# A change to a kernel

A Trainium2 kernel in Tile for eight cores. Each change is traced through the code before it is run; then its result is given, and at the end why.

## The inputs

From the reference program:

~~~python
kernel_name = 'mk_decoder_postln_d1_seqx_r4_f4fd8a'
~~~

The reference program's inputs, by name, type and shape, before any split over the cores:

~~~text
x: bfloat16 [4, 512, 512]
fside_BxS2xS2_0: bfloat16 [4, 512, 512]
ctx_1024: bfloat16 [4, 512, 256]
L0_attn_Wqkv: bfloat16 [512, 1536]
L0_attn_bqkv: bfloat16 [1536]
L0_attn_Wo: bfloat16 [512, 512]
L0_attn_bo: bfloat16 [512]
L0_ffn_gate_w: bfloat16 [16, 512]
L0_ffn_expert_bias: bfloat16 [16]
L0_ffn_w1: bfloat16 [16, 512, 352]
L0_ffn_w2: bfloat16 [16, 352, 512]
L0_ffn_w3: bfloat16 [16, 512, 352]
L0_ffn_sw1: bfloat16 [512, 704]
L0_ffn_sw2: bfloat16 [704, 512]
L0_ffn_sw3: bfloat16 [512, 704]
~~~

## The kernel

This version passes the check below.

~~~python
import numpy as np
import concourse.bass as bass
from concourse import mybir
from concourse.dve_ops import TENSOR_MUL_SAT
from concourse.masks import make_identity
BF = mybir.dt.bfloat16
F32 = mybir.dt.float32
F16 = mybir.dt.float16
OP = mybir.AluOpType
AF = mybir.ActivationFunctionType
AX = mybir.AxisListType
MAGIC = 1536.0
EPS_Q = 1e-6
FMAX = 3.4028234e38
GROUPS = [list(range(8))]
def input_shard_spec():
    b = ("core_a", "core_b")
    return {"x": (b, None, None), "fside_BxS2xS2_0": (b, None, None), "ctx_1024": (b, None, None)}
class K:
    def __init__(self, tc, ins, outs):
        self.tc, self.nc, self.ins, self.out = tc, tc.nc, ins, outs[0]
        self.n = 0
    def ps(self, shape, dt=F32, tag="ps", bufs=None):
        self.n += 1
        kw = {} if bufs is None else {"bufs": bufs}
        return self.psum.tile(shape, dt, tag=tag, name=f"ps{self.n}", **kw)
    def t(self, shape, dt, name, bufs=None, tag=None):
        self.n += 1
        kw = {} if bufs is None else {"bufs": bufs}
        return self.pool.tile(shape, dt, name=f"{name}_{self.n}", tag=tag or f"{name}_{self.n}", **kw)
    def copy(self, out, in_, eng):
        if eng == "v":
            self.nc.vector.tensor_copy(out, in_)
        else:
            self.nc.scalar.activation(out, in_, AF.Copy)
    def ag(self, o, i):
        tc = self.tc
        with tc.collective(replica_groups=GROUPS, shared_outs=[o], sems=1) as cc:
            (recv,) = cc.sems
            inc = cc.remote_dma_broadcast_einops(o, i, remote_sem=recv, repeat="R p f -> S p R f")
            cc.wait_inc(recv, 16, acquire=[o])
def kernel(tc, ins, outs):
    nc = tc.nc
    k = K(tc, ins, outs)
    V, S, G, T = nc.vector, nc.scalar, nc.gpsimd, nc.tensor
    out = outs[0]
    import ml_dtypes
    pp = np.arange(128)[:, None]
    ii = np.arange(128)[None, :]
    hm01 = np.zeros((2, 128, 2, 128), np.float32)
    hmneg = np.zeros((2, 128, 2, 128), np.float32)
    for h in range(2):
        own, oth = pp <= ii, pp <= ii + h - 1
        hm01[h] = np.stack([own, oth], 1)
        hmneg[h] = np.where(np.stack([own.T, oth.T], 1), 0.0, -30000.0)
    hm = np.stack([hm01, hmneg], 1).astype(ml_dtypes.bfloat16)
    mask_d = nc.inline_tensor(hm, name="cmask")
    cst_b = np.concatenate([np.broadcast_to(np.arange(256)[None], (128, 256)), (pp < ii)], 1)
    cstb_d = nc.inline_tensor(cst_b.astype(ml_dtypes.bfloat16), name="cstb")
    cst_f = np.concatenate([pp + 128 * np.arange(8)[None], np.broadcast_to(-2.4e-7 * np.arange(16)[None], (128, 16))], 1)
    cstf_d = nc.inline_tensor(cst_f.astype(np.float32), name="cstf")
    pid = nc.sync.partition_id()
    par = pid % 2
    order = tc.manual_schedule(engines={mybir.EngineType.PE, mybir.EngineType.SP})
    with order, tc.sbuf_pool(name="sb", bufs=1) as pool:
        k.pool = pool
        psA = tc.psum_pool(name="psA", bufs=2)
        k.psum = psA.__enter__()
        ps2 = lambda shape, dt=F32: k.ps(shape, dt, "s2", 3)
        t, ps = k.t, k.ps
        xk = t([128, 4, 512], BF, "xk", tag="xk")
        xv = ins["x"].rearrange("b (t p two) d -> (b two) p t d", two=2, p=128)
        nc.sync.dma_start(out=xk[:, 0:2, :], in_=xv[bass.ds(par, 1)].rearrange("o p t d -> p (o t) d"))
        nc.sync.dma_start(out=xk[:, 2:4, :], in_=xv[bass.ds(1 - par, 1)].rearrange("o p t d -> p (o t) d"))
        xo = xk[:, 0:2, :]
        wqkv = t([128, 4, 1536], BF, "wqkv", tag="T16")
        wq_v = ins["L0_attn_Wqkv"][:].rearrange("(c p) n -> p c n", p=128)
        for c in range(3):
            nc.sync.dma_start(out=wqkv[:, :, 512 * c : 512 * c + 512], in_=wq_v[:, :, 512 * c : 512 * c + 512])
        b12 = t([12, 128], BF, "b12")
        nc.scalar.dma_start(out=b12[:], in_=ins["L0_attn_bqkv"][:].rearrange("(c p) -> c p", p=128))
        bv = t([1, 512], BF, "bv")
        nc.scalar.dma_start(out=bv[:], in_=ins["L0_attn_bqkv"][1024:1536].rearrange("(o n) -> o n", o=1))
        bo = t([1, 512], BF, "bo")
        nc.scalar.dma_start(out=bo[:], in_=ins["L0_attn_bo"][:].rearrange("(o n) -> o n", o=1))
        mask = t([128, 2, 2, 128], BF, "mask")
        nc.sync.dma_start(out=mask[:], in_=mask_d[bass.ds(par, 1)].rearrange("o m p a n -> p (o m) a n"))
        wo = t([128, 4, 512], BF, "wo", tag="T4d")
        nc.sync.dma_start(out=wo[:], in_=ins["L0_attn_Wo"][:].rearrange("(c p) n -> p c n", p=128))
        w1q = t([128, 4, 512], BF, "w1q", tag="w1q")
        nc.sync.dma_start(out=w1q[:], in_=ins["fside_BxS2xS2_0"][0].rearrange("(c p) n -> p c n", p=128))
        w2q = t([128, 4, 256], BF, "w2q")
        nc.sync.dma_start(out=w2q[:], in_=ins["ctx_1024"][0].rearrange("(c p) n -> p c n", p=128))
        pair0 = nc.vector.partition_id() // 2 * 2
        gw = t([16, 512], BF, "gw")
        nc.scalar.dma_start(out=gw[:], in_=ins["L0_ffn_gate_w"][:])
        cstb = t([128, 384], BF, "cstb")
        nc.scalar.dma_start(out=cstb[:], in_=cstb_d[:])
        cstf = t([128, 24], F32, "cstf")
        nc.scalar.dma_start(out=cstf[:], in_=cstf_d[:])
        iota, triu, slotid = cstb[:, 0:256], cstb[:, 256:384], cstf[:, 0:8]
        eb = t([1, 16], BF, "eb")
        nc.scalar.dma_start(out=eb[:], in_=ins["L0_ffn_expert_bias"][:].rearrange("(o n) -> o n", o=1))
        SW1 = t([128, 4, 704], BF, "SW1")
        SW3 = t([128, 4, 704], BF, "SW3")
        SW2 = t([128, 6, 512], BF, "SW2")
        nc.sync.dma_start(out=SW1[:], in_=ins["L0_ffn_sw1"][:].rearrange("(c p) n -> p c n", p=128))
        nc.sync.dma_start(out=SW3[:], in_=ins["L0_ffn_sw3"][:].rearrange("(c p) n -> p c n", p=128))
        nc.sync.dma_start(out=SW2[:, 0:5, :], in_=ins["L0_ffn_sw2"][0:640, :].rearrange("(c p) n -> p c n", p=128))
        nc.sync.dma_start(out=SW2[0:64, 5, :], in_=ins["L0_ffn_sw2"][640:704, :])
        W1, W3 = {}, {}
        W2 = t([128, 8, 3, 512], BF, "W2", tag="W2")
        G.memset(W2[0:32, :, 2, :], 0.0)
        def load_w13(e, gate=None):
            W1[e] = t([128, 4, 352], BF, "W1", bufs=12, tag="W1")
            W3[e] = t([128, 4, 352], BF, "W3", bufs=12, tag="W3")
            if gate is not None:
                V.tensor_copy(W1[e][0:1, 0, 0:1], gate)
            nc.sync.dma_start(out=W1[e][:], in_=ins["L0_ffn_w1"][e].rearrange("(c p) i -> p c i", p=128))
            nc.sync.dma_start(out=W3[e][:], in_=ins["L0_ffn_w3"][e].rearrange("(c p) i -> p c i", p=128))
        def load_w2(e):
            nc.sync.dma_start(out=W2[:, e % 8, 0:2, :], in_=ins["L0_ffn_w2"][e][0:256, :].rearrange("(c p) d -> p c d", p=128))
            nc.sync.dma_start(out=W2[32:128, e % 8, 2, :], in_=ins["L0_ffn_w2"][e][256:352, :])
        def load_group(g, gate=None):
            for e in range(4 * g, 4 * g + 4):
                load_w13(e, gate if e == 4 * g else None)
                if g < 2:
                    load_w2(e)
        load_group(0)
        idb = t([128, 128], BF, "idb")
        make_identity(nc, idb[:])
        idf = t([128, 128], F32, "idf")
        make_identity(nc, idf[:])
        idh = t([128, 128], F16, "idh")
        make_identity(nc, idh[:])
        onesr = t([1, 128], BF, "onesr")
        V.memset(onesr[:], 1.0)
        onesf = t([128, 128], F32, "onesf")
        V.memset(onesf[:], 1.0)
        onesb = t([128, 128], BF, "onesb")
        G.memset(onesb[:], 1.0)
        zer = t([128, 128], BF, "zer")
        G.memset(zer[:], 0.0)
        epsln = t([128, 1], F32, "epsln")
        V.memset(epsln[:], 1e-5)
        dmy = t([1, 8], F32, "dmy")
        def act_table(i, func, after):
            S.activation(dmy[0:1, i : i + 1], after, func, scale=0.0)
        magic = t([128, 1], F32, "magic")
        V.memset(magic[:], MAGIC)
        wmx = t([128, 768], BF, "wmx", tag="xqT")
        wab = t([128, 4, 512], BF, "wab", tag="x1")
        U16 = mybir.dt.uint16
        for w_, n, lo in ((w1q, 512, 0), (w2q, 256, 512)):
            V.tensor_scalar(wab[:, :, 0:n].bitcast(U16), w_[:].bitcast(U16), 0x7FFF, None, OP.bitwise_and)
            V.tensor_tensor(wab[:, 0:2, 0:n], wab[:, 0:2, 0:n], wab[:, 2:4, 0:n], OP.max)
            V.tensor_tensor(wmx[:, lo : lo + n], wab[:, 0, 0:n], wab[:, 1, 0:n], OP.max)
        wz = t([128, 512], BF, "wz", tag="wr")
        V.memset(wz[:], 0.0)
        def warm(n, rhs=None, lhsT=None, bank=None):
            if n == 0:
                return
            rhs = wz[:] if rhs is None else rhs
            p_ = k.ps([128, 512], F32, "wm", 1) if bank is None else bank
            for _ in range(n):
                T.matmul(p_[:, 0 : rhs.free_size()], lhsT=idb[:] if lhsT is None else lhsT, rhs=rhs, start=True, stop=True)
        warm(9, lhsT=wz[:, 0:128], bank=ps([128, 512]))
        bT = t([128, 12], F32, "bT")
        p_ = ps([128, 12], BF)
        T.transpose(p_[:], b12[:], idb[0:12, 0:12])
        V.tensor_copy(bT[:], p_[:])
        xT = t([128, 4, 512], BF, "xT", tag="T4b")
        for jj in range(2):
            for c2 in range(2):
                p_ = ps([128, 2, 2, 128], BF)
                for ci in range(2):
                    for j in range(2):
                        c = 2 * c2 + ci
                        T.transpose(p_[:, ci, j, :], xk[:, 2 * jj + j, 128 * c : 128 * c + 128], idb[:])
                k.copy(xT[:, 2 * c2 : 2 * c2 + 2, 256 * jj : 256 * jj + 256], p_[:].rearrange("p c j n -> p c (j n)"), "v" if c2 else "s")
        qT = t([128, 4, 256], BF, "qT", tag="hq0")
        kT = t([128, 4, 512], BF, "kT", tag="T4c")
        va = t([128, 4, 16, 33], BF, "va", tag="T7")
        V.memset(va[:, :, :, 32:33], 1.0)
        sc_q = 1.0 / float(np.sqrt(32.0))
        def qk_proj(c):
            p_ = ps([128, 256])
            for d in range(4):
                T.matmul(p_[:], lhsT=wqkv[:, d, 128 * c : 128 * c + 128], rhs=xT[:, d, 0:256], start=d == 0, stop=d == 3)
            V.tensor_scalar(qT[:, c, :], p_[:], bT[:, c : c + 1], sc_q, OP.add, OP.mult)
            p_ = ps([128, 512])
            for d in range(4):
                T.matmul(p_[:], lhsT=wqkv[:, d, 512 + 128 * c : 512 + 128 * c + 128], rhs=xT[:, d, :], start=d == 0, stop=d == 3)
            if c % 2:
                V.tensor_scalar(kT[:, c, :], p_[:], bT[:, 4 + c : 5 + c], None, OP.add)
            else:
                S.activation(kT[:, c, :], p_[:], AF.Identity, bias=bT[:, 4 + c : 5 + c])
        def v_proj(j):
            p_ = ps([128, 512])
            for d in range(4):
                T.matmul(p_[:], lhsT=xT[:, d, 128 * j : 128 * j + 128], rhs=wqkv[:, d, 1024:1536], start=d == 0, stop=False)
            T.matmul(p_[:], lhsT=onesr[:], rhs=bv[:], start=False, stop=True)
            V.tensor_copy(va[:, j, :, 0:32], p_[:].rearrange("p (h n) -> p h n", h=16))
        ao = t([128, 2, 16, 32], BF, "ao", tag="ao")
        rl = t([128, 2, 16], F32, "rl")
        m01 = mask[:, 0]
        pts = {}
        def scores(c, cc):
            for rp in range(2):
                s_ = ps2([128, 2, 512])
                for ri in range(2):
                    r = 32 * (2 * rp + ri)
                    for a in range(2):
                        T.matmul(s_[:, ri, 256 * a : 256 * a + 256], lhsT=kT[r : r + 32, c, 256 * a : 256 * a + 128], rhs=qT[r : r + 32, c, :], start=True, stop=True)
                pt = t([128, 2, 2, 2, 128], BF, "pt1", bufs=3 if c == 2 else 4, tag="y" if c == 2 else "pt1")
                S.activation(pt[:].rearrange("p r a b n -> p r (a b n)"), s_[:], AF.Exp)
                V.tensor_tensor(pt[:, :, :, 0, :], pt[:, :, :, 0, :], m01.unsqueeze(1).to_broadcast([128, 2, 2, 128]), OP.mult)
                pts[(c, rp)] = pt
        def late(cp):
            for rp in range(2):
                s_ = ps2([128, 2, 2, 2, 128])
                for ri in range(2):
                    r = 32 * (2 * rp + ri)
                    for ci in range(2):
                        for a in range(2):
                            c = 2 * cp + ci
                            T.matmul(s_[:, ri, ci, a, :], lhsT=kT[r : r + 32, c, 256 * a + 128 : 256 * a + 256], rhs=qT[r : r + 32, c, 128:256], start=True, stop=True)
                pt = t([128, 2, 2, 2, 128], BF, "pt2", bufs=3, tag="pt2")
                S.activation(pt[:].rearrange("p r c a n -> p (r c a n)"), s_[:].rearrange("p r c a n -> p (r c a n)"), AF.Exp)
                v = pt[:].rearrange("p r c a n -> p (r c) a n")
                V.tensor_tensor(v, v, m01.unsqueeze(1).to_broadcast([128, 4, 2, 128]), OP.mult)
                pts[("l", cp, rp)] = pt
        def av(cp, fill=0):
            for tt in range(2):
                if fill:
                    warm(fill, bank=ps([128, 512]))
                o_ = ps([128, 8, 33])
                for hh in range(8):
                    ci, rr = hh // 4, hh % 4
                    h = 8 * cp + hh
                    p1, p2 = pts[(2 * cp + ci, rr // 2)], pts[("l", cp, rr // 2)]
                    blocks = [(p1[:, rr % 2, a, tt, :], va[:, 2 * a, h, :]) for a in range(2)]
                    if tt:
                        blocks += [(p2[:, rr % 2, ci, a, :], va[:, 2 * a + 1, h, :]) for a in range(2)]
                    for i, (l_, r_) in enumerate(blocks):
                        T.matmul(o_[:, hh, :], lhsT=l_, rhs=r_, start=i == 0, stop=i == len(blocks) - 1)
                rv_ = rl[:, tt, 8 * cp : 8 * cp + 8]
                V.reciprocal(rv_, o_[:, :, 32])
                V.tensor_tensor(ao[:, tt, 8 * cp : 8 * cp + 8, :], o_[:, :, 0:32], rv_.unsqueeze(2).to_broadcast([128, 8, 32]), OP.mult)
        qk_proj(0)
        qk_proj(1)
        scores(0, 0)
        scores(1, 0)
        v_proj(0)
        v_proj(2)
        late(0)
        v_proj(1)
        v_proj(3)
        qk_proj(2)
        scores(2, 1)
        qk_proj(3)
        scores(3, 1)
        av(0)
        late(1)
        aoT = t([128, 4, 256], BF, "aoT", tag="aoT")
        def ao_flip(c2):
            p_ = ps([128, 2, 2, 128], BF)
            for ci in range(2):
                for j in range(2):
                    T.transpose(p_[:, ci, j, :], ao[:, j].rearrange("p h n -> p (h n)")[:, 128 * (2 * c2 + ci) : 128 * (2 * c2 + ci) + 128], idb[:])
            k.copy(aoT[:, 2 * c2 : 2 * c2 + 2, :], p_[:].rearrange("p c j n -> p c (j n)"), "v")
        ao_flip(0)
        av(1, 3)
        warm(3, bank=ps([128, 512]))
        def attention_true_max():
            for tt in range(2):
                nj = 2 * (tt + 1)
                for h in range(16):
                    c, r = h // 4, 32 * (h % 4)
                    s_ = ps([128, nj, 128])
                    n = 0
                    for jb in range(tt + 1):
                        for a in range(2):
                            T.matmul(s_[:, n, :], lhsT=qT[r : r + 32, c, 128 * tt : 128 * tt + 128], rhs=kT[r : r + 32, c, 256 * a + 128 * jb : 256 * a + 128 * jb + 128], start=True, stop=True)
                            n += 1
                    sm = t([128, 4, 128], F32, "sm", bufs=4, tag="pt1")
                    if tt:
                        V.tensor_copy(sm[:, 0:2, :], s_[:, 0:2, :])
                    V.tensor_tensor(sm[:, nj - 2 : nj, :], s_[:, nj - 2 : nj, :], mask[:, 1], OP.add)
                    nm = t([128, 1], F32, "nm", bufs=2, tag="nm")
                    V.tensor_reduce(nm[:], sm[:, 0:nj, :], AX.XY, OP.max, negate=True)
                    pe = t([128, 4, 128], BF, "pe", bufs=4, tag="pt1")
                    S.activation(pe[:, 0:nj, :], sm[:, 0:nj, :], AF.Exp, bias=nm[:])
                    pt_ = ps([128, 4, 128], BF)
                    for j in range(nj):
                        T.transpose(pt_[:, j, :], pe[:, j, :], idb[:])
                    pt = t([128, 4, 128], BF, "ptf", bufs=3, tag="pt2")
                    V.tensor_copy(pt[:, 0:nj, :], pt_[:, 0:nj, :])
                    o_ = ps([128, 33])
                    for j in range(nj):
                        T.matmul(o_[:], lhsT=pt[:, j, :], rhs=va[:, 2 * (j % 2) + j // 2, h, :], start=j == 0, stop=j == nj - 1)
                    rs = t([128, 1], F32, "rs", bufs=2, tag="rs")
                    V.reciprocal(rs[:], o_[:, 32:33])
                    V.tensor_scalar(ao[:, tt, h, :], o_[:, 0:32], rs[:], None, OP.mult)
        psA.__exit__(None, None, None)
        psB = tc.psum_pool(name="psB", bufs=7)
        k.psum = psB.__enter__()
        flag = t([1, 1], mybir.dt.int32, "flag")
        act_table(0, AF.Sqrt, pts[("l", 1, 1)][0:1, 0, 0, 0, 0:1])
        def layernorm(src, dst, tagn):
            for i in range(2):
                st = t([128, 6], F32, "lnst", bufs=2, tag="lnst")
                mv = t([128, 2], F32, "lnmv", bufs=2, tag="lnmv")
                sd = t([128, 1], F32, "lnsd", bufs=2, tag="lnsd")
                rstd = t([128, 1], F32, "lnr", bufs=2, tag="lnr")
                V.bn_stats(st[:], src[i])
                V.bn_aggr(mv[:], st[:])
                S.activation(sd[:], mv[:, 1:2], AF.Sqrt, bias=epsln[:])
                V.reciprocal(rstd[:], sd[:])
                if i == 0:
                    nmr = t([128, 1], F32, "lnm", bufs=2, tag="lnm")
                    V.scalar_tensor_tensor(nmr[:], mv[:, 0:1], -1.0, rstd[:], OP.mult, OP.mult)
                    S.activation(dst[i], src[i], AF.Identity, bias=nmr[:], scale=rstd[:])
                else:
                    V.tensor_scalar(dst[i], src[i], mv[:, 0:1], rstd[:], OP.subtract, OP.mult)
        def amax_tok(src, nch, dst, cols):
            for i in range(2):
                p_ = ps([128, nch, 128])
                for c in range(nch):
                    T.transpose(p_[:, c, :], src[i][:, 128 * c : 128 * c + 128], idf[:])
                V.tensor_reduce(cols[:, i, :], p_[:], AX.X, OP.max, apply_absolute_value=True)
            V.tensor_tensor(dst, cols[:, 0, :], cols[:, 1, :], OP.max)
        cols1 = t([128, 2, 4], F32, "cols1")
        x1 = t([128, 2, 512], F32, "x1", tag="x1")
        send1 = t([128, 4], F32, "send1")
        def post_attn(early=lambda: None):
            pp_ = [ps([128, 512]) for _ in range(2)]
            for tt in range(2):
                T.matmul(pp_[tt][:], lhsT=idb[:], rhs=xo[:, tt, :], start=True, stop=False)
                T.matmul(pp_[tt][:], lhsT=onesr[:], rhs=bo[:], start=False, stop=False)
            early()
            st = t([128, 2, 6], F32, "pst", bufs=2, tag="pst")
            mv = t([128, 2, 2], F32, "pmv", bufs=2, tag="pmv")
            sd = t([128, 2, 2], F32, "psd", bufs=2, tag="psd")
            nmr = t([128, 1], F32, "lnm", bufs=2, tag="lnm")
            for tt in range(2):
                for c in range(4):
                    T.matmul(pp_[tt][:], lhsT=aoT[:, c, 128 * tt : 128 * tt + 128], rhs=wo[:, c, :], start=False, stop=c == 3)
                V.bn_stats(st[:, tt, :], pp_[tt][:])
                V.bn_aggr(mv[:, tt, :], st[:, tt, :])
                S.activation(sd[:, tt, 0:1], mv[:, tt, 1:2], AF.Sqrt, bias=epsln[:])
                if tt == 0:
                    V.reciprocal(sd[:, 0, 1:2], sd[:, 0, 0:1])
                    V.scalar_tensor_tensor(nmr[:], mv[:, 0, 0:1], -1.0, sd[:, 0, 1:2], OP.mult, OP.mult)
                    S.activation(x1[:, 0, :], pp_[0][:], AF.Identity, bias=nmr[:], scale=sd[:, 0, 1:2])
            V.reciprocal(sd[:, 1, 1:2], sd[:, 1, 0:1])
            V.tensor_scalar(x1[:, 1, :], pp_[1][:], mv[:, 1, 0:1], sd[:, 1, 1:2], OP.subtract, OP.mult)
            amax_tok([x1[:, 0, :], x1[:, 1, :]], 4, send1[:], cols1)
        rwi = t([128, 6], F32, "rwi")
        def early():
            p_ = ps([128, 6, 128], BF)
            for c in range(6):
                T.transpose(p_[:, c, :], wmx[:, 128 * c : 128 * c + 128], idb[:])
            V.tensor_reduce(rwi[:], p_[:], AX.X, OP.max, apply_absolute_value=True)
            ok = t([128, 32], F32, "ok")
            okc = t([128, 1], F32, "okc")
            rlf = rl[:].rearrange("p a h -> p (a h)")
            V.tensor_scalar(ok[:], rlf, 1e20, None, OP.is_lt)
            V.scalar_tensor_tensor(ok[:], rlf, 1e-30, ok[:], OP.is_gt, OP.mult)
            V.tensor_reduce(okc[:], ok[:], AX.X, OP.add)
            okc_.append(okc)
        okc_ = []
        with tc.manual_schedule(engines={mybir.EngineType.DVE, mybir.EngineType.Activation}):
            ao_flip(1)
            post_attn(early)
        rw1, rw2 = rwi[:, 0:4], rwi[:, 4:6]
        okp = ps([1, 1])
        T.matmul(okp[:], lhsT=okc_[0][:], rhs=onesf[:, 0:1], start=True, stop=True)
        V.tensor_scalar(flag[:], okp[:], 4095.5, None, OP.is_lt)
        V.tensor_scalar(rwi[:], rwi[:], EPS_Q, None, OP.max)
        V.reciprocal(rwi[:], rwi[:])
        bad = nc.values_load(flag[0:1, 0:1], engines=[mybir.EngineType.PE, mybir.EngineType.DVE, mybir.EngineType.Activation, mybir.EngineType.Pool, mybir.EngineType.SP], min_val=0, max_val=1)
        with tc.If(bad > 0, preferred_fallthrough_block=False):
            attention_true_max()
            ao_flip(0)
            ao_flip(1)
            post_attn()
        def bcast_row(col, n, eng, tagn="dg"):
            p_ = ps([128, n, 128])
            dg = t([128, 4, 128], F32, tagn, bufs=1, tag=tagn)
            for c in range(0, n, 2):
                if eng is V:
                    V.tensor_tensor(dg[:, c : c + 2, :], idf[:].unsqueeze(1).to_broadcast([128, 2, 128]), col[:, c : c + 2].unsqueeze(2).to_broadcast([128, 2, 128]), OP.mult)
                else:
                    for i in range(c, c + 2):
                        S.activation(dg[:, i, :], idf[:], AF.Copy, scale=col[:, i : i + 1])
                T.matmul(p_[:, c : c + 2, :], lhsT=onesf[:], rhs=dg[:, c : c + 2, :], start=True, stop=True)
            return p_[:].rearrange("p a b -> p (a b)")
        def smooth_quant(xs_in, wq, rw, nd, tagn, send, gate_group, post=None):
            nch = nd // 128
            allm = t([128, 8, nch], F32, f"allm{tagn}")
            k.ag(allm[:], send[:])
            ax = t([128, nch], F32, f"ax{tagn}")
            V.tensor_tensor(ax[:], allm[:, bass.ds(pair0, 1), :].rearrange("p o c -> p (o c)"), allm[:, bass.ds(pair0 + 1, 1), :].rearrange("p o c -> p (o c)"), OP.max)
            raw = t([128, nch], F32, f"raw{tagn}")
            V.scalar_tensor_tensor(raw[:], ax[:], EPS_Q, rw, OP.max, OP.mult)
            sv = t([128, nch], F32, f"sv{tagn}")
            S.activation(sv[:], raw[:], AF.Sqrt)
            V.tensor_scalar(sv[:], sv[:], EPS_Q, None, OP.max)
            rv = t([128, nch], F32, f"rv{tagn}")
            V.reciprocal(rv[:], sv[:])
            s_row = bcast_row(sv, nch, V)
            r_row = bcast_row(rv, nch, S, "dg2")
            load_group(gate_group, allm[0:1, 0, 0:1])
            scales = t([128, 6], F32, f"scl{tagn}")
            xqT = t([128, nch, 2, 128], BF, f"xqT{tagn}", tag="xqT")
            wqT = t([128, nch, 4, 128], BF, f"wqT{tagn}", tag="xk")
            def quant(src, row, idx, dstT, i, feng, nwarm):
                y = t([128, nd], F32, "y", bufs=3, tag="y")
                V.tensor_tensor(y[:], src, row, OP.mult)
                mx = t([128, 1], F32, f"mx{tagn}", bufs=3, tag=f"mx{tagn}")
                V.tensor_reduce(mx[:], y[:], AX.X, OP.max, apply_absolute_value=True)
                V.tensor_scalar(scales[:, idx : idx + 1], mx[:], EPS_Q, 1.0 / 127.0, OP.max, OP.mult)
                inv = t([128, 1], F32, f"inv{tagn}", bufs=3, tag=f"inv{tagn}")
                V.reciprocal(inv[:], scales[:, idx : idx + 1])
                q = t([128, nd], F16, "q", bufs=3, tag="q")
                S.activation(q[:], y[:], AF.Identity, bias=magic[:], scale=inv[:])
                p_ = ps([128, nch, 128], F16)
                for c in range(nch):
                    T.transpose(p_[:, c, :], q[:, 128 * c : 128 * c + 128], idh[:])
                if feng is S:
                    S.activation(dstT[:, :, i, :], p_[:], AF.Copy, bias=-MAGIC)
                else:
                    feng.tensor_scalar(dstT[:, :, i, :], p_[:], -MAGIC, None, OP.add)
                warm(nwarm, q[:], idh[:])
                return q
            for i in range(4):
                quant(wq[:, i, :], s_row, 2 + i, wqT, i, S, 2)
            quant(xs_in[0], r_row, 0, xqT, 0, S, 2)
            q = quant(xs_in[1], r_row, 1, xqT, 1, S, 0)
            if tagn == "1":
                act_table(1, AF.Silu, q[0:1, 0:1])
            wrow = bcast_row(scales[:, 2:6], 4, V)
            wr = t([128, 512], F32, "wr", tag="wr")
            S.activation(wr[:], wrow, AF.Copy)
            hs = []
            if post is not None:
                post(None, None)
            for i in range(2):
                p_ = ps([128, 512])
                for c in range(nch):
                    T.matmul(p_[:], lhsT=xqT[:, c, i, :], rhs=wqT[:, c].rearrange("p a b -> p (a b)"), start=c == 0, stop=c == nch - 1)
                h_ = t([128, 512], F32, f"hq{i}", tag=f"hq{i}")
                V.scalar_tensor_tensor(h_[:], p_[:], scales[:, i : i + 1], wr[:], OP.mult, OP.mult)
                hs.append(h_)
                if post is not None:
                    post(i, h_)
            return hs
        h1 = smooth_quant([x1[:, 0, :], x1[:, 1, :]], w1q, rw1, 512, "1", send1, 1)
        a = t([128, 2, 256], F32, "a", tag="aoT")
        for i in range(2):
            sg = t([128, 256], F32, "sg", bufs=2, tag="sg")
            S.activation(sg[:], h1[i][:, 0:256], AF.Silu)
            V.tensor_tensor(a[:, i, :], sg[:], h1[i][:, 256:512], OP.mult)
        act_table(2, AF.Sqrt, sg[0:1, 0:1])
        send2 = t([128, 2], F32, "send2")
        cols2 = t([128, 2, 2], F32, "cols2")
        amax_tok([a[:, 0, :], a[:, 1, :]], 2, send2[:], cols2)
        gwT = t([128, 4, 16], BF, "gwT")
        p_ = ps([128, 4, 16], BF)
        for c in range(4):
            T.transpose(p_[:, c, :], gw[:, 128 * c : 128 * c + 128], idb[0:16, 0:16])
        V.tensor_copy(gwT[:], p_[:])
        ebr = t([128, 16], F32, "ebr")
        p_ = ps([128, 16])
        T.matmul(p_[:], lhsT=onesr[:], rhs=eb[:], start=True, stop=True)
        V.tensor_tensor(ebr[:], p_[:], cstf[:, 8:24], OP.add)
        x2p = t([128, 2, 512], F32, "x2p", tag="T4b")
        x2 = t([128, 2, 512], F32, "x2", tag="T4d")
        x2T = t([128, 4, 256], BF, "x2T", tag="w1q")
        x2L = t([128, 4, 256], BF, "x2L", tag="T4c")
        gm = t([128, 2, 8], F32, "gm")
        V.memset(gm[:], -1e30)
        offB = t([128, 17], F32, "offB")
        V.memset(offB[:, 16:17], 1e9)
        order2 = tc.manual_schedule(engines={mybir.EngineType.DVE, mybir.EngineType.Activation})
        ln2 = {}
        def flip(src, dst, j, eng):
            p_ = ps([128, 4, 128], BF)
            for c in range(4):
                T.transpose(p_[:, c, :], src[:, j, 128 * c : 128 * c + 128], idb[:])
            k.copy(dst[:, :, 128 * j : 128 * j + 128], p_[:], eng)
        def post2(i, h_):
            if i is None:
                order2.__enter__()
                return
            if i == 1:
                ln2["xh"] = xh = t([128, 2, 512], BF, "xh", tag="hq0")
                mv, sd, rstd = ln2[0]
                V.reciprocal(rstd[:], sd[:])
                nmr = t([128, 1], F32, "lnm", bufs=2, tag="lnm")
                V.scalar_tensor_tensor(nmr[:], mv[:, 0:1], -1.0, rstd[:], OP.mult, OP.mult)
                S.activation(x2[:, 0, :], x2p[:, 0, :], AF.Identity, bias=nmr[:], scale=rstd[:])
                S.activation(xh[:, 0, :], x2[:, 0, :], AF.Copy)
            st = t([128, 6], F32, "lnst", bufs=2, tag="lnst")
            mv = t([128, 2], F32, "lnmv", bufs=2, tag="lnmv")
            sd = t([128, 1], F32, "lnsd", bufs=2, tag="lnsd")
            rstd = t([128, 1], F32, "lnr", bufs=2, tag="lnr")
            V.tensor_tensor(x2p[:, i, :], h_[:], x1[:, i, :], OP.add)
            V.bn_stats(st[:], x2p[:, i, :])
            V.bn_aggr(mv[:], st[:])
            S.activation(sd[:], mv[:, 1:2], AF.Sqrt, bias=epsln[:])
            ln2[i] = (mv, sd, rstd)
            if i == 1:
                ln2["xl"] = xl = t([128, 2, 512], BF, "xl", tag="hq1")
                V.tensor_tensor(xl[:, 0, :], x2[:, 0, :], xh[:, 0, :], OP.subtract)
                V.reciprocal(rstd[:], sd[:])
                V.tensor_scalar(x2[:, 1, :], x2p[:, 1, :], mv[:, 0:1], rstd[:], OP.subtract, OP.mult)
                S.activation(xh[:, 1, :], x2[:, 1, :], AF.Copy)
                act_table(3, AF.Sigmoid, xh[0:1, 1, 0:1])
        smooth_quant([a[:, 0, :], a[:, 1, :]], w2q, rw2, 256, "2", send2, 2, post2)
        xh, xl = ln2["xh"], ln2["xl"]
        flip(xh, x2T, 0, "v")
        flip(xl, x2L, 0, "v")
        V.tensor_tensor(xl[:, 1, :], x2[:, 1, :], xh[:, 1, :], OP.subtract)
        flip(xh, x2T, 1, "v")
        flip(xl, x2L, 1, "v")
        lg = ps([128, 2, 16])
        for j in range(2):
            for n, src in enumerate((x2T, x2L)):
                for c in range(4):
                    T.matmul(lg[:, j, :], lhsT=src[:, c, 128 * j : 128 * j + 128], rhs=gwT[:, c, :], start=n == 0 and c == 0, stop=n == 1 and c == 3)
        sc = t([128, 2, 16], F32, "sc")
        S.activation(sc[:], lg[:], AF.Sigmoid)
        act_table(4, AF.Silu, sc[0:1, 0, 0:1])
        scb = t([128, 2, 16], F32, "scb")
        V.tensor_tensor(scb[:], sc[:], ebr[:].unsqueeze(1).to_broadcast([128, 2, 16]), OP.add)
        V.tensor_reduce(gm[:, :, 0:4], scb[:].rearrange("p t (g e) -> p t g e", g=4), AX.X, OP.max)
        top = t([128, 2, 8], F32, "top")
        gsel = t([128, 2, 4], F32, "gsel")
        msk = t([128, 2, 16], F32, "msk")
        top4 = t([128, 2, 8], F32, "top4")
        for j in range(2):
            V.max(top[:, j, :], gm[:, j, :])
            V.tensor_scalar(gsel[:, j, :], gm[:, j, 0:4], top[:, j, 1:2], 1.0, OP.is_ge, OP.subtract)
        V.scalar_tensor_tensor(
            msk[:].rearrange("p t (g e) -> p (t g) e", g=4),
            gsel[:].rearrange("p t g -> p (t g)").unsqueeze(2).to_broadcast([128, 8, 4]),
            1e30,
            scb[:].rearrange("p t (g e) -> p (t g) e", g=4),
            OP.mult,
            OP.add,
        )
        selb = t([128, 2, 32], BF, "selb")
        nsel = t([128, 2, 16], F32, "nsel")
        for j in range(2):
            V.max(top4[:, j, :], msk[:, j, :])
            V.tensor_scalar(selb[:, j, 0:16], msk[:, j, :], top4[:, j, 3:4], None, OP.is_ge)
        ci = t([128, 2, 16], F32, "ci")
        for j in range(2):
            V.tensor_tensor_scan(ci[:, j, :], onesf[:, 0:16], selb[:, j, 0:16], 0.0, OP.mult, OP.add)
        V.tensor_tensor(selb[:, :, 16:32], ci[:], selb[:, :, 0:16], OP.subtract)
        V.tensor_scalar(nsel[:], selb[:, :, 0:16], -1000.0, 1000.0, OP.mult, OP.add)
        U = [ps([128, 2, 256]) for _ in range(3)] + [k.ps([128, 2, 256], F32, "wm", 1)]
        Y = [ps([128, 2, 256]) for _ in range(2)]
        flat = lambda b: b[:].rearrange("p a b -> p (a b)")
        nu = [0]
        def next_u():
            nu[0] += 1
            return U[(nu[0] - 1) % 4]
        def up_shared(c):
            n = 128 if c < 5 else 64
            u = next_u()
            for m, w in ((0, SW1), (1, SW3)):
                for d in range(4):
                    T.matmul(u[0:n, m, :], lhsT=w[:, d, 128 * c : 128 * c + n], rhs=x2T[:, d, :], start=d == 0, stop=d == 3)
            h_ = t([128, 256], BF, "hc", bufs=3, tag="pt2")
            sg = t([128, 256], BF, "sgc", bufs=3, tag="q")
            S.activation(sg[0:n], u[0:n, 0, :], AF.Silu)
            return h_[0:n], u[0:n, 1, :], sg[0:n], c
        def mul_shared(h_, u, sg, c):
            V.tensor_tensor(h_, u, sg, OP.mult)
        def down_shared(h_, u, sg, c):
            n = 128 if c < 5 else 64
            for j in range(2):
                T.matmul(flat(Y[j]), lhsT=h_[:, 128 * j : 128 * j + 128], rhs=SW2[0:n, c, :], start=c == 0, stop=c == 5)
        sh = [up_shared(0), up_shared(1)]
        mul_shared(*sh[0])
        cp = ps([128, 64])
        T.matmul(cp[:, 0:16], lhsT=triu, rhs=selb[:, 0, 0:16], start=True, stop=True)
        T.matmul(cp[:, 16:32], lhsT=onesb[:], rhs=selb[:, 0, 0:16], start=True, stop=False)
        T.matmul(cp[:, 16:32], lhsT=triu, rhs=selb[:, 1, 0:16], start=False, stop=True)
        for j in range(2):
            T.matmul(cp[:, 32:64], lhsT=onesb[:], rhs=selb[:, j, :], start=j == 0, stop=j == 1)
        I32 = mybir.dt.int32
        offi = t([1, 16], I32, "offi")
        cnti = t([1, 16], I32, "cnti")
        rk = t([128, 2, 16], F32, "rk")
        V.tensor_scalar(offi[:], cp[0:1, 48:64], 1024.0, None, OP.min)
        V.tensor_tensor(rk[:], cp[:, 0:32].rearrange("p (j e) -> p j e", j=2), nsel[:], OP.add)
        ET = mybir.EngineType
        why = "clamped when it is computed"
        _, offs = nc.values_load_multi_w_load_instructions(offi[0:1, 1:16], engines=[ET.DVE, ET.Activation, ET.Pool], min_val=0, max_val=1024, skip_runtime_bounds_check_because=why)
        win = lambda e: slice(0, 256) if e == 0 else bass.ds(offs[e - 1], 256)
        V.tensor_scalar(cnti[:], cp[0:1, 32:48], 1.0, 256.0, OP.max, OP.min)
        V.tensor_copy(offB[:, 0:16], cp[:, 48:64])
        P = [t([128, 1280], BF, "P0", tag="T4c"), t([128, 1280], BF, "P1", tag="xk")]
        todo = list(range(16))
        def build_P(n):
            for _ in range(min(n, len(todo))):
                e = todo.pop(0)
                for j in range(2):
                    V.tensor_scalar(P[j][:, win(e)], iota, rk[:, j, e : e + 1], None, OP.is_equal)
        build_P(2)
        mul_shared(*sh[1])
        for c in range(2, 6):
            down_shared(*sh[c - 2])
            sh.append(up_shared(c))
            build_P(4)
            mul_shared(*sh[c])
        _, cnts = nc.values_load_multi_w_load_instructions(cnti[0:1, :], engines=[ET.PE, ET.DVE], min_val=1, max_val=256, skip_runtime_bounds_check_because=why)
        sr = [T.shape_register(e) for e in range(16)]
        sv = [V.shape_register(e) for e in range(16)]
        for e in range(0, 16, 4):
            T.move_shape(sr[e : e + 4], [[(1, cnts[e + i])] for i in range(4)])
        for c in (4, 5):
            down_shared(*sh[c])
        zb = t([128, 2, 512], BF, "zb", tag="aoT")
        for j in range(2):
            S.activation(zb[:, j, :], flat(Y[j]), AF.Copy)
        xg = t([128, 4, 1280], BF, "xg", tag="T16")
        G.memset(xg[:, :, 1024:1280], 0.0)
        xge = {0: xg[:, :, 0:256]}
        yT = [t([128, 2, 1280], BF, "yTa", tag="T4b"), t([128, 2, 1280], BF, "yTb", tag="T4d")]
        wslot = t([128, 8], F32, "wslot")
        PT = t([128, 8, 256], BF, "PT", tag="x1")
        def gather(half, d):
            u = next_u()
            for j in range(2):
                T.matmul(flat(u), lhsT=xh[:, j, 128 * d : 128 * d + 128], rhs=P[j][:, 512 * half : 512 * half + 512], start=j == 0, stop=j == 1)
            k.copy(xg[:, d, 512 * half : 512 * half + 512], flat(u), "v" if d % 2 else "s")
        def slot_weights():
            sel = t([128, 2, 16], F32, "sel")
            V.tensor_tensor(sel[:], selb[:, :, 0:16], sc[:], OP.mult)
            wsum = t([128, 2], F32, "wsum")
            V.tensor_reduce(wsum[:], sel[:], AX.X, OP.add)
            V.reciprocal(wsum[:], wsum[:])
            cwb = t([128, 2, 16], BF, "cwb")
            V.tensor_tensor(cwb[:], sel[:], wsum[:].unsqueeze(2).to_broadcast([128, 2, 16]), OP.mult)
            wp = ps([128, 8, 16])
            for s in range(8):
                for j in range(2):
                    T.matmul(wp[:, s, :], lhsT=P[j][:, 128 * s : 128 * s + 128], rhs=cwb[:, j, :], start=j == 0, stop=j == 1)
            ge = t([128, 8, 17], F32, "ge")
            V.tensor_tensor(ge[:], slotid.unsqueeze(2).to_broadcast([128, 8, 17]), offB[:].unsqueeze(1).to_broadcast([128, 8, 17]), OP.is_ge)
            V.tensor_tensor(ge[:, :, 0:16], ge[:, :, 0:16], ge[:, :, 1:17], OP.subtract)
            V.tensor_tensor(ge[:, :, 0:16], ge[:, :, 0:16], wp[:], OP.mult)
            V.tensor_reduce(wslot[:], ge[:, :, 0:16], AX.X, OP.add)
        def flip_P(s0):
            p_ = ps([128, 4, 256], BF)
            for s in range(4):
                for j in range(2):
                    T.transpose(p_[:, s, 128 * j : 128 * j + 128], P[j][:, 128 * (s0 + s) : 128 * (s0 + s) + 128], idb[:])
            k.copy(PT[:, s0 : s0 + 4, :], p_[:], "v")
        def fetch(e):
            if 0 < e < 16:
                x_ = t([128, 4, 256], BF, "xge", bufs=3, tag="y")
                (V if e < 3 else G).tensor_copy(x_[:], xg[:, :, win(e)])
                xge[e] = x_[:]
        def up(e, c, h_):
            u = next_u()
            lo = (0, 128, 224)[c]
            for m, w in ((0, W1[e]), (1, W3[e])):
                for d in range(4):
                    T.matmul(u[:, m, :].shape_from_register(sr[e]), lhsT=w[:, d, lo : lo + 128], rhs=xge[e][:, d, :].shape_from_register(sr[e]), start=d == 0, stop=d == 3)
            sg = t([128, 256], BF, "sgc", bufs=3, tag="q")
            S.activation(sg[:], u[:, 0, :], AF.Silu)
            V.custom_op(TENSOR_MUL_SAT, out=h_[:, c, :].shape_from_register(sv[e]), in0=u[:, 1, :].shape_from_register(sv[e]), in1=sg[:].shape_from_register(sv[e]), s0=FMAX, s1=-FMAX)
        def down(e, c, h_):
            for d in range(4):
                T.matmul(Y[2 * (e % 2) + d // 2][:, d % 2, :].shape_from_register(sr[e]), lhsT=W2[:, e % 8, c, 128 * d : 128 * d + 128], rhs=h_[:, c, :].shape_from_register(sr[e]), start=c == 0 and d % 2 == 0, stop=c == 2 and d % 2 == 1)
            if c < 2:
                return
            for i in range(2):
                k.copy(yT[i][:, :, win(e)], Y[2 * (e % 2) + i][:], "v" if i or e % 4 == 3 else "s")
            if e < 8:
                load_w2(e + 8)
            if e < 4:
                load_w13(e + 12)
        pend = []
        def step(e, c, h_):
            up(e, c, h_)
            pend.append((e, c, h_))
            if len(pend) > 3:
                down(*pend.pop(0))
        he = lambda: t([128, 3, 256], BF, "he", bufs=3, tag="pt2")
        for d in range(4):
            gather(0, d)
        for e in range(0, 16, 4):
            V.move_shape(sv[e : e + 4], [[(1, cnts[e + i])] for i in range(4)])
        h_ = he()
        step(0, 0, h_)
        gather(1, 0)
        gather(1, 1)
        step(0, 1, h_)
        gather(1, 2)
        gather(1, 3)
        step(0, 2, h_)
        fetch(1)
        flip_P(0)
        fetch(2)
        flip_P(4)
        slot_weights()
        Y += [ps([128, 2, 256]) for _ in range(2)]
        for b in (2, 3):
            T.matmul(flat(Y[b]), lhsT=zer[:], rhs=xh[:, 0, :], start=True, stop=True)
        fetch(3)
        for e in range(1, 16):
            h_ = he()
            for c in range(3):
                step(e, c, h_)
            fetch(e + 3)
        yps = [flat(U[0]), flat(U[1])]
        for j in range(2):
            for n, src in enumerate((xh, xl, zb)):
                T.matmul(yps[j], lhsT=idb[:], rhs=src[:, j, :], start=n == 0, stop=False)
        while pend:
            down(*pend.pop(0))
        warm(4, xh[:, 0, :], idb[:], flat(U[2]))
        U[2:] = []
        Y.clear()
        def combine(s, yb):
            for j in range(2):
                T.matmul(yps[j], lhsT=PT[:, s, 128 * j : 128 * j + 128], rhs=yb, start=False, stop=s == 7)
        for s in range(8):
            p_ = ps([128, 4, 128], BF)
            for d in range(4):
                T.transpose(p_[:, d, :], yT[d // 2][:, d % 2, 128 * s : 128 * s + 128], idb[:])
            if s % 2 == 0:
                yb = t([128, 2, 512], BF, "yb", bufs=4, tag="pt1")
            dst, src = yb[:, s % 2, :], p_[:].rearrange("p c n -> p (c n)")
            if s in (1, 3, 5):
                S.activation(dst, src, AF.Copy, scale=wslot[:, s : s + 1])
            else:
                V.tensor_scalar(dst, src, wslot[:, s : s + 1], None, OP.mult)
            if s == 5:
                act_table(5, AF.Sqrt, dst[0:1, 0:1])
            pend.append((s, dst))
            if len(pend) > 2:
                combine(*pend.pop(0))
        while pend:
            combine(*pend.pop(0))
        xf = t([128, 2, 512], BF, "xf", tag="ao")
        layernorm(yps, [xf[:, 0, :], xf[:, 1, :]], "3")
        order2.__exit__(None, None, None)
        ya = t([128, 8, 1024], BF, "ya", tag="W2")
        k.ag(ya[:], xf[:].rearrange("p t d -> p (t d)"))
        ov = out.rearrange("b (t p two) d -> b two p t d", two=2, p=128)
        for r in range(8):
            [nc.sync, nc.scalar][r % 2].dma_start(out=ov[r // 2][r % 2], in_=ya[:, r, :].rearrange("p (t d) -> p t d", t=2))
        psB.__exit__(None, None, None)
~~~

## The check

Each version is built for the chip and then run in the instruction-level simulator with its race detector on. The run must end, and the outputs must be finite and agree with the reference within bounds. A version can fail by a data race, a semaphore race, a deadlock, NaN or inf, wrong values, a read of memory that it has not written, or a refusal by the build. The simulator fills memory that was never written with NaN and refuses most reads of bytes that still belong to an earlier tile. Tile gives a tile its slot at its first write; tiles of one tag take their slots in the order in which the code first writes them, while other ready work may be reordered; a deadlock over slots is found when the kernel is built. The race detector takes semaphore waits and drains, with what follows from them, as order. Queue order serves between TensorE's matmuls and transposes, except in the row-tile case below; on another engine it does not order a compute instruction's write after an earlier compute instruction's read, whatever the distance. It also counts as data races, when nothing orders them, two engines on one PSUM bank and 32-partition quadrant, reads included; two matmuls from different row tiles of one tiling mode into one bank and quadrant; and two Pool instructions in which different Q7 cores both read or both write the same 16 partitions, the cores being counted from each operand's start partition. A wait on an engine's compute instruction covers its earlier compute instructions. Most reads of SBUF or PSUM bytes last written under another tensor's name are refused, padding included.

## Change 1, to the kernel above

~~~diff
--- before.py
+++ after.py
@@ -148,13 +148,6 @@
             S.activation(dmy[0:1, i : i + 1], after, func, scale=0.0)
         magic = t([128, 1], F32, "magic")
         V.memset(magic[:], MAGIC)
-        wmx = t([128, 768], BF, "wmx", tag="xqT")
-        wab = t([128, 4, 512], BF, "wab", tag="x1")
-        U16 = mybir.dt.uint16
-        for w_, n, lo in ((w1q, 512, 0), (w2q, 256, 512)):
-            V.tensor_scalar(wab[:, :, 0:n].bitcast(U16), w_[:].bitcast(U16), 0x7FFF, None, OP.bitwise_and)
-            V.tensor_tensor(wab[:, 0:2, 0:n], wab[:, 0:2, 0:n], wab[:, 2:4, 0:n], OP.max)
-            V.tensor_tensor(wmx[:, lo : lo + n], wab[:, 0, 0:n], wab[:, 1, 0:n], OP.max)
         wz = t([128, 512], BF, "wz", tag="wr")
         V.memset(wz[:], 0.0)
         def warm(n, rhs=None, lhsT=None, bank=None):
@@ -254,6 +247,13 @@
         v_proj(0)
         v_proj(2)
         late(0)
+        wmx = [t([128, 512], BF, "wmxa", tag="xqT"), t([128, 256], BF, "wmxb")]
+        wab = t([128, 4, 512], BF, "wab", tag="x1")
+        U16 = mybir.dt.uint16
+        for i, (w_, n) in enumerate(((w1q, 512), (w2q, 256))):
+            V.tensor_scalar(wab[:, :, 0:n].bitcast(U16), w_[:].bitcast(U16), 0x7FFF, None, OP.bitwise_and)
+            V.tensor_tensor(wab[:, 0:2, 0:n], wab[:, 0:2, 0:n], wab[:, 2:4, 0:n], OP.max)
+            V.tensor_tensor(wmx[i][:], wab[:, 0, 0:n], wab[:, 1, 0:n], OP.max)
         v_proj(1)
         v_proj(3)
         qk_proj(2)
@@ -333,17 +333,15 @@
         cols1 = t([128, 2, 4], F32, "cols1")
         x1 = t([128, 2, 512], F32, "x1", tag="x1")
         send1 = t([128, 4], F32, "send1")
-        def post_attn(early=lambda: None):
+        def post_attn(mid=lambda: None):
             pp_ = [ps([128, 512]) for _ in range(2)]
-            for tt in range(2):
-                T.matmul(pp_[tt][:], lhsT=idb[:], rhs=xo[:, tt, :], start=True, stop=False)
-                T.matmul(pp_[tt][:], lhsT=onesr[:], rhs=bo[:], start=False, stop=False)
-            early()
             st = t([128, 2, 6], F32, "pst", bufs=2, tag="pst")
             mv = t([128, 2, 2], F32, "pmv", bufs=2, tag="pmv")
             sd = t([128, 2, 2], F32, "psd", bufs=2, tag="psd")
             nmr = t([128, 1], F32, "lnm", bufs=2, tag="lnm")
             for tt in range(2):
+                T.matmul(pp_[tt][:], lhsT=idb[:], rhs=xo[:, tt, :], start=True, stop=False)
+                T.matmul(pp_[tt][:], lhsT=onesr[:], rhs=bo[:], start=False, stop=False)
                 for c in range(4):
                     T.matmul(pp_[tt][:], lhsT=aoT[:, c, 128 * tt : 128 * tt + 128], rhs=wo[:, c, :], start=False, stop=c == 3)
                 V.bn_stats(st[:, tt, :], pp_[tt][:])
@@ -353,15 +351,17 @@
                     V.reciprocal(sd[:, 0, 1:2], sd[:, 0, 0:1])
                     V.scalar_tensor_tensor(nmr[:], mv[:, 0, 0:1], -1.0, sd[:, 0, 1:2], OP.mult, OP.mult)
                     S.activation(x1[:, 0, :], pp_[0][:], AF.Identity, bias=nmr[:], scale=sd[:, 0, 1:2])
+                    mid()
             V.reciprocal(sd[:, 1, 1:2], sd[:, 1, 0:1])
             V.tensor_scalar(x1[:, 1, :], pp_[1][:], mv[:, 1, 0:1], sd[:, 1, 1:2], OP.subtract, OP.mult)
             amax_tok([x1[:, 0, :], x1[:, 1, :]], 4, send1[:], cols1)
         rwi = t([128, 6], F32, "rwi")
+        def w_max(i, lo, hi):
+            p_ = ps([128, hi - lo, 128], BF)
+            for c in range(hi - lo):
+                T.transpose(p_[:, c, :], wmx[i][:, 128 * c : 128 * c + 128], idb[:])
+            V.tensor_reduce(rwi[:, lo:hi], p_[:], AX.X, OP.max, apply_absolute_value=True)
         def early():
-            p_ = ps([128, 6, 128], BF)
-            for c in range(6):
-                T.transpose(p_[:, c, :], wmx[:, 128 * c : 128 * c + 128], idb[:])
-            V.tensor_reduce(rwi[:], p_[:], AX.X, OP.max, apply_absolute_value=True)
             ok = t([128, 32], F32, "ok")
             okc = t([128, 1], F32, "okc")
             rlf = rl[:].rearrange("p a h -> p (a h)")
@@ -372,13 +372,16 @@
         okc_ = []
         with tc.manual_schedule(engines={mybir.EngineType.DVE, mybir.EngineType.Activation}):
             ao_flip(1)
-            post_attn(early)
+            early()
+            post_attn(lambda: w_max(0, 0, 4))
         rw1, rw2 = rwi[:, 0:4], rwi[:, 4:6]
         okp = ps([1, 1])
         T.matmul(okp[:], lhsT=okc_[0][:], rhs=onesf[:, 0:1], start=True, stop=True)
         V.tensor_scalar(flag[:], okp[:], 4095.5, None, OP.is_lt)
-        V.tensor_scalar(rwi[:], rwi[:], EPS_Q, None, OP.max)
-        V.reciprocal(rwi[:], rwi[:])
+        def w_inv(lo, hi):
+            V.tensor_scalar(rwi[:, lo:hi], rwi[:, lo:hi], EPS_Q, None, OP.max)
+            V.reciprocal(rwi[:, lo:hi], rwi[:, lo:hi])
+        w_inv(0, 4)
         bad = nc.values_load(flag[0:1, 0:1], engines=[mybir.EngineType.PE, mybir.EngineType.DVE, mybir.EngineType.Activation, mybir.EngineType.Pool, mybir.EngineType.SP], min_val=0, max_val=1)
         with tc.If(bad > 0, preferred_fallthrough_block=False):
             attention_true_max()
@@ -466,6 +469,8 @@
         send2 = t([128, 2], F32, "send2")
         cols2 = t([128, 2, 2], F32, "cols2")
         amax_tok([a[:, 0, :], a[:, 1, :]], 2, send2[:], cols2)
+        w_max(1, 4, 6)
+        w_inv(4, 6)
         gwT = t([128, 4, 16], BF, "gwT")
         p_ = ps([128, 4, 16], BF)
         for c in range(4):
~~~

### Trace

1. The hunks, in order.
   - Setup: removes the `wmx` [128,768] (tag "xqT") and `wab` (tag "x1") block from before `wz`.
   - After `late(0)`: the block returns with `wmx` as a list. It holds "wmxa" [128,512] in tag "xqT" and "wmxb" [128,256] under its own new tag.
   - `post_attn`: the parameter becomes `mid`. The residual and bias matmuls move into the `tt` loop, and `mid()` runs after the tt=0 activation.
   - `w_max(i, lo, hi)`: new function. It uses one PSUM tile of tag "ps" and writes columns lo:hi of `rwi`. `early` keeps only the `rl` test.
   - Manual DVE/Activation section: `early()` runs before `post_attn(lambda: w_max(0, 0, 4))`. `w_inv(0, 4)` replaces the whole-width clamp and reciprocal.
   - After the `amax_tok` of `a`: `w_max(1, 4, 6)` and `w_inv(4, 6)` are added.

2. Names. `wmx`, `U16` and `wab` have no use between the old and the new place: `warm` and the projections use `wz`, `idb`, `wqkv` and `xT`. `w_max` is defined before the lambda that calls it and is called after `wmx` exists. The kernel-level loop variable `i` is new, but `act_table`, `up` and `quant` take `i` as a parameter or bind it themselves. The dropped kernel-level `lo` is bound locally in `up` and is a parameter of `w_max` and `w_inv`. No name is left undefined.

3. Shapes.
   - i=0, n=512: `wab[:, :, 0:512].bitcast(U16)` matches `w1q` [128,4,512]. The fold takes chunks 0:2 against 2:4, then chunk 0 against chunk 1 into `wmx[0][:]`, 512 wide.
   - i=1, n=256: the destination is `wmx[1][:]`, 256 wide.
   - `w_max(0,0,4)`: c=0..3 read columns 0..511 of `wmxa`, and `p_` is [128,4,128] BF, 1024 B of a 2048 B bank. The reduce gives [128,4] into `rwi[:,0:4]`.
   - `w_max(1,4,6)`: c=0,1 read columns 0..255 of `wmxb`, giving [128,2] into `rwi[:,4:6]`.
   - The old code put chunks 0..3 and 4..5 in those same columns. The values are unchanged and every read is in bounds.

4. Are the transposes legal? Their operands are bf16 in SBUF, with `idb` bf16 and a bf16 PSUM output. The Trainium skill's PSUM page says a transpose of 2-byte elements writes pairs as whole words. With unit step and runs of 128, every pair is aligned. The later read is on VectorE with one PSUM tensor input, which that page allows in any dtype. The output `rwi` is fp32 in SBUF. Legal.

5. Who writes `rwi` before each read?
   - `rw1 = rwi[:, 0:4]` is read by `V.scalar_tensor_tensor(raw[:], ax[:], EPS_Q, rw, OP.max, OP.mult)` in the first `smooth_quant`. `w_max(0,0,4)` and `w_inv(0,4)` precede it in trace order.
   - Columns 4:6 are not touched by `w_inv(0, 4)`, so nothing unwritten is read there.
   - `rw2` is first read in the second `smooth_quant`, called well below `w_inv(4, 6)`.
   - Tile records these read-after-write and write-after-write relations, including the in-place max and reciprocal, and places the waits. Closed.

6. Does the conditional repeat lose anything? Inside `tc.If`, `post_attn()` uses the default `mid=lambda: None`, so `rwi` is not rewritten and keeps its inverted columns 0:4. Both branches leave the same `rwi`. `wmxb` is written before the block and read after it on both paths. Closed.

7. Accumulation groups. In the loop, tt=0 on `pp_[0]` runs `start=True` with `idb`/`xo`, then the bias with `start=False`, then four `aoT` products, the last with `stop=c == 3`. `mid` then transposes into its own tile. After that tt=1 opens `pp_[1]` with `start=True`. The PSUM page says a transpose clears its bank's bits. `pp_[0]` is complete by then, `pp_[1]` has not begun, and each live tile has its own bank. Neither sum loses its bits.

8. PSUM slots. psB has seven "ps" slots and PE keeps code order. First writes run: `ao_flip(1)`, `pp_[0]`, `w_max`, `pp_[1]`, amax tile 0, amax tile 1, `okp`. That is seven tiles, so none waits for a slot. The later `w_max(1)` tile is released by its own reduce, which depends on nothing after it. The two rows `s_row` and `r_row` held in the second `smooth_quant` come afterwards. No slot cycle follows.

9. SBUF slots. Tag "x1" (bufs=1) is first written by `wab`, then `x1`, then `PT`. `x1` waits for the last read of `wab`, which is the i=1 max into `wmx[1]`. That max needs only the `w2q` DMA and earlier DVE work. Tag "xqT" goes `wmxa`, `xqT1`, `xqT2`. `xqT1` waits for the transposes of `w_max(0)`, which PE issues during `post_attn`, far earlier. Had `wmxb` shared "xqT", its late read would have held `xqT1`, but its tag is its own.

10. Does the manual order deadlock? DVE in the section runs the `ao_flip(1)` copy, the `ok` tests, tt=0 `bn_stats` to `scalar_tensor_tensor`, the `rwi` reduce, then tt=1. PE runs the flip, tt=0 matmuls, `wmxa` transposes, tt=1 matmuls, amax transposes. Each DVE entry needs only PE entries that precede its successors. The reduce needs the `wmxa` transposes, which need DVE max operations traced before the section. Activation does the tt=0 square root and `x1[:, 0, :]`, and `mid` adds nothing there. `early()` reads only `rl`, finished by `av(1, 3)`. No cycle.

11. Races. The `bitwise_and` at i=1 rewrites `wab[:, :, 0:256]` after the i=0 max read it. DVE queue order alone would not serve, but Tile tracks write-after-read on the tile. PE writing `w_max`'s bank while DVE reads `pp_[0]` touches different banks. PE refilling a slot after an engine's read is ordered by the tile release. No semaphore is written by hand here.

12. Space. `wmxa` is 1024 B in "xqT", whose largest tile is `xqT1` at 2048 B, so that tag is unchanged. `wmxb` adds 512 B. In bytes per partition:
   - W1 and W3 67584, W2 24576, SW1 to SW3 17408, T16 12288;
   - pt1 8192, y and pt2 12288, T4b and T4d 10240, T7 4224;
   - xk, w1q, x1 and T4c 16384, q 3072, dg, dg2 and sg 6144;
   - xqT, wr, hq0, hq1, ao, aoT and w2q 14336;
   - `b12`, `bv`, `bo`, mask, gw, cstb, cstf and eb 5248, constants 2304, rl 128, small tiles about 4450.

   The sum is about 208870, or about 209380 with `wmxb`, against roughly 208 KiB = 212992. About 3.6 KB remain.

13. Weighing. No fault was found. The riskiest new access is the late read of `wmxb` with the late write of `rwi[:, 4:6]`. It is closed by `t([128, 256], BF, "wmxb")` having its own slot and by `w_inv(4, 6)` preceding the second `smooth_quant`. The remaining doubt is SBUF margin and slot scheduling that the printed lines cannot fully show. The forecast is a pass.

Verdict before the run: it passes the check (chance of passing: 88 in 100).

### Result

The version passed the check.

## Why change 1 passed

A near version deadlocked:

~~~text
concourse.bass_interp.DeadlockException: Deadlock detected!
Tile xqT1_399_1519 (needed by I-1607, InstActivation from kernel.py::435) is waiting for a slot of tag 'xqT' of pool 'sb' (bufs=1); all of that tag's slots are held by wmx_68_337.
If the tiles on a line above must be live at the same time, raise bufs= for their tag or give some of them another tag.
Core 0, ins I-1636, InstMatmult from kernel.py::455 deadlocked waiting for instruction I-1607, InstActivation from kernel.py::435 to complete in instruction I-1636
Core 0, ins I-1637, InstMatmult from kernel.py::455 deadlocked waiting for instruction I-1607, InstActivation from kernel.py::435 to complete in instruction I-1637
[cut]
~~~

From that version to this one:

~~~diff
--- before.py
+++ after.py
@@ -248,11 +248,11 @@
         v_proj(2)
         late(0)
-        wmx = t([128, 768], BF, "wmx", tag="xqT")
+        wmx = [t([128, 512], BF, "wmxa", tag="xqT"), t([128, 256], BF, "wmxb")]
         wab = t([128, 4, 512], BF, "wab", tag="x1")
         U16 = mybir.dt.uint16
-        for w_, n, lo in ((w1q, 512, 0), (w2q, 256, 512)):
+        for i, (w_, n) in enumerate(((w1q, 512), (w2q, 256))):
             V.tensor_scalar(wab[:, :, 0:n].bitcast(U16), w_[:].bitcast(U16), 0x7FFF, None, OP.bitwise_and)
             V.tensor_tensor(wab[:, 0:2, 0:n], wab[:, 0:2, 0:n], wab[:, 2:4, 0:n], OP.max)
-            V.tensor_tensor(wmx[:, lo : lo + n], wab[:, 0, 0:n], wab[:, 1, 0:n], OP.max)
+            V.tensor_tensor(wmx[i][:], wab[:, 0, 0:n], wab[:, 1, 0:n], OP.max)
         v_proj(1)
         v_proj(3)
@@ -357,8 +357,8 @@
             amax_tok([x1[:, 0, :], x1[:, 1, :]], 4, send1[:], cols1)
         rwi = t([128, 6], F32, "rwi")
-        def w_max(lo, hi):
+        def w_max(i, lo, hi):
             p_ = ps([128, hi - lo, 128], BF)
-            for c in range(lo, hi):
-                T.transpose(p_[:, c - lo, :], wmx[:, 128 * c : 128 * c + 128], idb[:])
+            for c in range(hi - lo):
+                T.transpose(p_[:, c, :], wmx[i][:, 128 * c : 128 * c + 128], idb[:])
             V.tensor_reduce(rwi[:, lo:hi], p_[:], AX.X, OP.max, apply_absolute_value=True)
         def early():
@@ -374,5 +374,5 @@
             ao_flip(1)
             early()
-            post_attn(lambda: w_max(0, 4))
+            post_attn(lambda: w_max(0, 0, 4))
         rw1, rw2 = rwi[:, 0:4], rwi[:, 4:6]
         okp = ps([1, 1])
@@ -470,5 +470,5 @@
         cols2 = t([128, 2, 2], F32, "cols2")
         amax_tok([a[:, 0, :], a[:, 1, :]], 2, send2[:], cols2)
-        w_max(4, 6)
+        w_max(1, 4, 6)
         w_inv(4, 6)
         gwT = t([128, 4, 16], BF, "gwT")
~~~

The easiest place to break is the slot of tag "xqT", with `bufs=1`, because change 1 moves part of the weight-maximum read far down the code. `w_max(1, 4, 6)` now transposes after the first `smooth_quant`. The PE is under `tc.manual_schedule`, so those transposes stay behind that call's matmuls, which need `xqT1`.

In the near version one `wmx` [128,768] in "xqT" served both reads. Its message says `xqT1_399_1519`, needed by I-1607, waits for a slot held by `wmx_68_337`, and matmuls I-1636 and I-1637 wait for I-1607. The printed code gives the rest of the cycle: `wmx` is freed only after the `w_max(4, 6)` transposes, which stand behind those matmuls on the PE.

The message fits the rule that Tile releases a tile only after all its accesses: a tile keeps its slot until its last reader is done.

Here `wmx = [t([128, 512], BF, "wmxa", tag="xqT"), t([128, 256], BF, "wmxb")]` gives the late-read part its own tag. `wmxa` is last read in `w_max(0, 0, 4)`, inside `post_attn` and before `xqT1`. In the kernel before the change, all six transposes stood in `early`, also ahead of `xqT1`, so one tile sufficed.

Columns agree: `rwi[:, 4:6]` is filled and inverted before `rw2` is read.

The trace in hindsight. Step 9 decided it: `wmxa` is freed early, and "its tag is its own" for `wmxb`; it also foresaw that sharing "xqT" would hold `xqT1`, as the near run shows.

Step 2 is false in "The kernel-level loop variable `i` is new". `kernel` already has `for i in range(2):` around `a[:, i, :]`, which rebinds `i` before its use there, so the outcome is untouched. The same step is also wrong to list `up` among the functions that take or bind `i`: `up` does not use `i` at all, which changes nothing either.

The other counts hold: seven first writes on seven "ps" slots, 512 B added for `wmxb`, about 3.5 KB left of about 208 KiB, with the small tiles an estimate.

The pass settles the open doubts in step 13 about SBUF margin and slot scheduling in the build. It settles nothing about a chip.

To carry over. When a read of a tile in a single-slot tag is moved later, check whether the tag's next tile is needed by work ahead of that read on a manually ordered engine; if only part of the tile is read late, see which tag holds that part.
